# A change to a kernel

A Trainium2 kernel in raw Bass. Each change is traced through the code before it is run; then its result is given, and at the end why.

## The inputs

From the reference program:

~~~python
kernel_name = 'mk_flamingo_gated_d1_seqx_r8_4a3878'
~~~

The reference program's inputs, by name, type and shape:

~~~text
x: float32 [16, 128, 128]
ctx_1024: float32 [16, 128, 128]
g_xattn: float32 [1]
g_ffn: float32 [1]
L0_xattn_Wq: float32 [128, 128]
L0_xattn_bq: float32 [128]
L0_xattn_Wk: float32 [128, 128]
L0_xattn_bk: float32 [128]
L0_xattn_Wv: float32 [128, 128]
L0_xattn_bv: float32 [128]
L0_xattn_Wo: float32 [128, 128]
L0_xattn_bo: float32 [128]
L0_ffn_gate_w: float32 [128, 8]
L0_ffn_gate_b: float32 [8]
L0_ffn_w1: float32 [8, 128, 512]
L0_ffn_b1: float32 [8, 512]
L0_ffn_w2: float32 [8, 512, 128]
L0_ffn_b2: float32 [8, 128]
~~~

## The kernel

This version passes the check below. Parts that the changes do not touch are left out, as marked.

~~~python
import numpy as np
import concourse.bass as bass
from concourse import mybir
from contextlib import ExitStack
SEQS, QLEN, D = 16, 128, 128
HEADS, HD = 16, 8
EXPERTS, HID = 8, 512
TOKENS = SEQS * QLEN
P = 128
CHUNK = 4
CT = CHUNK * QLEN
CHUNKS = SEQS // CHUNK
PAIRS = HEADS // 2
TERMS = 6
SLOTS = 8
HALVES = 2
ROWS = 64
RING = 2
NPART = 3
VW = HD + 1
VZ = 2 * VW
HC = HID // P
CAP = TOKENS + P
TILES = TOKENS // P + EXPERTS - 1
XW = D + EXPERTS
RW = 144
SCALE_AT, SHIFT_AT, TOKEN_AT = XW, XW + 1, XW + 2
WROW = HID + HC * D + HC
WARM = 10
EPS = 1e-5
GROUP = CHUNK
GROUPS = SEQS // GROUP
EARLY = -(-((SEQS - GROUP) * QLEN - EXPERTS * (P - 1)) // P)
LATE = TILES - EARLY
FIRST_PACK = (("wk", D), ("bk", 1), ("wq", D), ("bq", 1), ("ident", P), ("bv", 1))
VALUE_PACK = (("wv", D),)
LATE_PACK = (("wo", D), ("wog", EXPERTS), ("gate_w", EXPERTS), ("centre", P), ("wo_rows", D), ("bo_col", 1),
             ("expert_no", EXPERTS), ("region", EXPERTS), ("upto", EXPERTS * EXPERTS), ("tiles_no", TILES),
             ("token_no", SEQS), ("spare", RW))
HALF_PACK = (("identb", P), ("before", P))
ROW_PACK = (("bo", D), ("bog", EXPERTS), ("gate_b", EXPERTS), ("gates", 2))
TERM_PARTS = {"q": (0, 1, 2, 0, 1, 0), "k": (0, 0, 0, 1, 1, 2)}
def build(nc, io):
    fp32, bf16 = mybir.dt.float32, mybir.dt.bfloat16
    i32, u32 = mybir.dt.int32, mybir.dt.uint32
    ALU, ACT, AX = mybir.AluOpType, mybir.ActivationFunctionType, mybir.AxisListType
    ds = bass.ds
    rows_dram = nc.dram_tensor("rows_dram", [EXPERTS * CAP + P, RW], fp32, kind="Internal").ap()
    with ExitStack() as ctx:
        def sb(name, shape, dt=fp32):
            return ctx.enter_context(nc.sbuf_tensor(name, shape, dt))
        def sem(name):
            return ctx.enter_context(nc.semaphore(name))
# ... lines 54 to 56 left out
        def field(pack, fields, name, width=None):
            at = 0
            for n, w in fields:
                if n == name:
                    return packs[pack][:, at:at + (width or w)]
                at += w
        wk, bk, wq, bq, ident, bv = (field("first", FIRST_PACK, n) for n, _ in FIRST_PACK)
        wv = field("value", VALUE_PACK, "wv")
        wox = field("late", LATE_PACK, "wo", XW)
        (_, wog, gate_w, centre, wo_rows, bo_col, expert_no, region, upto, tiles_no, token_no, spare) = (
            field("late", LATE_PACK, n) for n, _ in LATE_PACK)
        upto = upto.rearrange("p (e f) -> p e f", e=EXPERTS)
        token_no = token_no.bitcast(i32)
        identb, before = (field("half", HALF_PACK, n) for n, _ in HALF_PACK)
        box = field("row", ROW_PACK, "bo", XW)
        _, bog, gate_b, gate_in = (field("row", ROW_PACK, n) for n, _ in ROW_PACK)
        gates = sb("gates", [P, 2])
# ... lines 74 to 76 left out
        b2g = sb("b2g", [P, EXPERTS, D])
        x = sb("x", [P, SEQS, XW])
        routed = sb("routed", [P, SEQS, RW])
# ... lines 80 to 90 left out
        stack = {n: sb(f"{n}_stack", [P, CHUNKS, PAIRS, CT], bf16) for n in "qk"}
# ... lines 92 to 106 left out
        earlier = [sb(f"earlier{g}", [P, EXPERTS], bf16) for g in range(GROUPS)]
# ... lines 108 to 112 left out
        done = sb("done", [P, EXPERTS + 1])
        tab8 = sb("tab8", [P, EXPERTS, EXPERTS])
        past = sb("past", [P, LATE, EXPERTS])
        tile_e, tile_r, tile_at = (sb(n, [P, LATE]) for n in ("tile_e", "tile_r", "tile_at"))
        first_at = sb("first_at", [P, 1])
        tab = sb("tab", [1, 2 * TILES], i32)
        pad_rows = sb("pad_rows", [1, EXPERTS], i32)
        R = 6
        assert EARLY < R
        spaces = {n: stack[n][:, 0:3, :, :].rearrange("p c g t -> p (c g t)").bitcast(fp32) for n in "qk"}
        used = {"q": 0, "k": 0}
        def take(n, place_):
            used[place_] += n
            assert used[place_] <= spaces[place_].shape[-1]
            return spaces[place_][:, used[place_] - n:used[place_]]
        wexp = sb("wexp", [P, EXPERTS, WROW])
        w1cur = [take(HID + HC, "q") for u in range(R)]
        rows = [take(RW, "q") for u in range(R)]
        scaled = [take(D, "q") for u in range(R)]
        rowsT = [take(P, "q") for u in range(R)]
        hidT = [take(HC * P, "k").rearrange("p (c t) -> p c t", c=HC) for u in range(R)]
        result = [take(D, "k") for u in range(R)]
        pairs = [ctx.enter_context(nc.psum_tensor(f"pair{i}", [P, 2 * CT], fp32)) for i in range(3)]
        act_bank, dve_bank = (ctx.enter_context(nc.psum_tensor(f"bank{i}", [P, CT], fp32)) for i in (6, 7))
        bank = [pair[:, k * CT:(k + 1) * CT] for pair in pairs for k in range(2)]
# ... lines 138 to 144 left out
        ranks = dve_bank[:, 424:424 + (GROUP + 1) * EXPERTS].rearrange("p (t e) -> p t e", e=EXPERTS)
# ... lines 146 to 152 left out
        s_gates, s_spare = sem("gates_ready"), sem("spare_stored")
# ... lines 154 to 172 left out
            "gate_logits_shifted", "gate_exp_ready", "choice_ready", "earlier_choices_summed", "ranks_ready",
            "row_places_ready"))
        s_scat, s_scat_last = sem("first_rows_scattered"), sem("last_rows_scattered")
        s_taba, s_tabb, s_padrow, s_pad = (sem(n) for n in ("early_table_ready", "late_table_ready", "pad_rows_ready", "pads_stored"))
        s_tile = [sem(f"tile_loaded_{u}") for u in range(R)]
        s_out = [sem(f"result_stored_{u}") for u in range(R)]
        s_wexp, s_b2g, s_w1 = sem("expert_weights_loaded"), sem("b2_gated"), sem("w1_in_place")
        s_z, s_tt, s_ttc, s_up, s_ra, s_rv, s_down, s_xb2, s_res = (sem(n) for n in (
            "rows_scaled", "rows_transposed", "rowsT_ready", "hidden_ready", "relu_by_act", "relu_by_dve",
            "expert_out_ready", "rows_with_b2_ready", "result_ready"))
        class Order:
            def __init__(self, eng, s):
                self.eng, self.sem, self.n = eng, s, 0
            def after(self, ins):
                self.n += 1
                ins.then_inc(self.sem, 1)
                self.eng.wait_ge(self.sem, self.n)
        def wait(eng, s, value):
            if value > 0:
                eng.wait_ge(s, value)
        def chunk(c):
            return slice(c * CHUNK, (c + 1) * CHUNK)
        def tok(u):
            return slice(u * QLEN, (u + 1) * QLEN)
        def seq_of(n):
            return n // CHUNK, tok(n % CHUNK)
        ALL_STACK = 16 * TERMS
        LAG_MT, LAG_S2, LAG_PV, LAG_HT = 1, 2, 3, 4
        STEPS = SEQS + LAG_HT
        FRONT_K, FRONT_Q, FRONT_G = {1: 2, 4: 3}, {2: 2, 5: 3}, {3: 2, 6: 3}
        MOMENTS = {8: 0, 12: 1, 16: 2}
        CHOOSE, WEIGH, PLACE = {9: 0, 13: 1, 17: 2}, {9: 0, 13: 1, 17: 2}, {10: 0, 14: 1, 18: 2}
        def items(n):
            return [n - lag if 0 <= n - lag < SEQS else None for lag in (0, LAG_MT, LAG_S2, LAG_PV, LAG_HT)]
# ... lines 207 to 221 left out
        def front_bank(n, c):
            if c < 2:
                return bank[{"k": (0, 3), "q": (2, 5)}[n][c]]
            return bank[2 * home[n, c, 0]]
        def turned_bank(c):
            return bank[(1, 4)[c]] if c < 2 else bank[2 * home["k", c, 0] + 1]
        def value_bank(c):
            return bank[(6, 7)[c]] if c < 2 else bank[2 * home["q", c, 0] + 1]
        def group(g):
            return slice(g * GROUP, (g + 1) * GROUP)
        def pad(eng, e):
            first = eng.value_load(pad_rows[0:1, e:e + 1], min_val=0, max_val=EXPERTS * CAP)
            eng.dma_start(rows_dram[ds(first, P), :], spare).then_inc(s_pad, 16)
        def out_place(t):
            if t < EARLY - 1:
                return bank[6][:, t * D:(t + 1) * D]
            return bank[5 + (t - EARLY + 1) % 2][:, 0:D]
        PADS_SP = 5
        block = ctx.enter_context(nc.Block())
        @block.sync
        def _(sp):
            def load_x(c):
                sp.dma_start(x[:, chunk(c), 0:D], io["x"][:, chunk(c), :]).then_inc(s_xin[c], 16)
            def load_ctx(c):
                sp.dma_start(ctxT[:, c * CT:(c + 1) * CT], io["ctxT"][:, c * CT:(c + 1) * CT]).then_inc(s_cin[c], 16)
            def slots(c):
                zeros = io["zeros"].to_broadcast([2 * HD, PAIRS * CT])
                for n, slot, source in (("k", 6, io["minus"]), ("k", 7, zeros), ("q", 6, zeros), ("q", 7, zeros)):
                    sp.dma_start(stack[n][slot:P:SLOTS, c].rearrange("r g t -> r (g t)"), source).then_inc(s_slots[c], 16)
# ... lines 251 to 260 left out
            def fill_lower(n, c):
                fill(n, c, 1)
                fill(n, c, 2)
# ... lines 264 to 284 left out
            for m in range(SEQS):
# ... lines 286 to 290 left out
                if m == 11:
                    sp.dma_start(b2g[:, :, :].rearrange("p e d -> p (e d)"), io["b2"].to_broadcast([P, EXPERTS * D])).then_inc(s_b2, 16)
                    sp.wait_ge(s_late, 16)
                    sp.dma_start(rows_dram[EXPERTS * CAP:EXPERTS * CAP + P, :], spare).then_inc(s_spare, 16)
                if m >= SEQS - EXPERTS:
                    e = m - (SEQS - EXPERTS)
                    sp.dma_start(wexp[:, e, :], io["wexp"][e * P:(e + 1) * P, :]).then_inc(s_wexp, 16)
            def load_tile(t):
                first = sp.value_load(tab[0:1, TILES + t:TILES + t + 1], min_val=0, max_val=EXPERTS * CAP)
                wait(sp, s_out[t % R], 16 * (t // R))
                sp.dma_start(rows[t % R], rows_dram[ds(first, P), :]).then_inc(s_tile[t % R], 16)
            sp.wait_ge(s_taba, 1)
            sp.wait_ge(s_scat, 16 * (SEQS - GROUP))
            for t in range(EARLY):
                load_tile(t)
            sp.wait_ge(s_padrow, 1)
            for e in range(PADS_SP):
                pad(sp, e)
            sp.wait_ge(s_tabb, 1)
            sp.wait_ge(s_spare, 16)
            sp.wait_ge(s_pad, 16 * EXPERTS)
            sp.wait_ge(s_scat_last, 16 * GROUP)
            for t in range(EARLY, TILES):
                load_tile(t)
            for u in range(R):
                sp.wait_ge(s_out[u], 16 * len(range(u, TILES, R)))
        @block.gpsimd
        def _(pool):
            order = Order(pool, s_pool)
            G = nc.gpsimd
# ... lines 321 to 325 left out
            def powers(c):
                pool.wait_ge(s_veps, c + 1)
                order.after(G.tensor_tensor(rstd[:, chunk(c)], veps[:, chunk(c)], power[:, chunk(c)], ALU.pow))
                order.after(G.tensor_tensor(shift[:, chunk(c)], mv[:, chunk(c), 0], rstd[:, chunk(c)], ALU.mult))
                order.after(G.tensor_scalar(shift[:, chunk(c)], shift[:, chunk(c)], -1.0, 0.0, ALU.mult, ALU.add))
                G.tensor_tensor(std[:, chunk(c)], veps[:, chunk(c)], rstd[:, chunk(c)], ALU.mult).then_inc(s_shift1, 1)
            def normalise(c):
                wait(pool, s_xt, c - RING + 1)
                for b in range(CHUNK):
                    at = c * CHUNK + b
                    ins = G.tensor_scalar(xn[c % RING][:, b, :], x[:, at, 0:D], rstd[:, at:at + 1], shift[:, at:at + 1],
                                          ALU.mult, ALU.add)
                ins.then_inc(s_xn["pool"], 1)
# ... lines 339 to 353 left out
            def powers2(g):
                pool.wait_ge(s_veps2, g + 1)
                G.tensor_tensor(rstd2[:, group(g)], veps2[:, group(g)], power[:, group(g)], ALU.pow).then_inc(s_rstd2, 1)
# ... lines 357 to 364 left out
            def scatter(seqs):
                for t in seqs:
                    pool.wait_ge(s_routed, t // GROUP + 1)
                    pool.indirect_dma_start(rows_dram, bass.IndirectOffsetOnAxis(ap=rowpos[:, t:t + 1], axis=0),
                                            routed[:, t, :], None).then_inc(s_scat if t < SEQS - GROUP else s_scat_last, 16)
# ... lines 370 to 421 left out
            powers2(3)
            scatter((12, 13, 14, 15))
            for t in range(TILES):
                pool.wait_ge(s_res, t + 1)
                pool.indirect_dma_start(io["out"], bass.IndirectOffsetOnAxis(
                    ap=rows[t % R][:, TOKEN_AT:TOKEN_AT + 1].bitcast(u32), axis=0), result[t % R], None,
                    bounds_check=TOKENS - 1, oob_is_err=False).then_inc(s_out[t % R], 16)
        @block.scalar
        def _(act):
            A = nc.scalar.activation
            act.dma_start(packs["first"][:, :], io["first"]).then_inc(s_first, 16)
            act.dma_start(ctxT[:, 0:CT], io["ctxT"][:, 0:CT]).then_inc(s_cin[0], 16)
            act.wait_ge(s_ones, 1)
# ... lines 435 to 440 left out
            def high(n, c):
                act.wait_ge(s_proj[n], c + 1)
                if c >= RING:
                    act.wait_ge(s_stack[n][c - RING], ALL_STACK)
                A(part[n][c % RING][:, 0, :], front_bank(n, c), ACT.Identity, bias=bk if n == "k" else bq)\
                    .then_inc(s_high[n], 1)
            def middle(n):
                act.wait_ge(s_rest[n], 1)
                A(part[n][0][:, 1, :], rest[n][0][:, :], ACT.Copy).then_inc(s_mid[n], 1)
            def turn_out(c):
                act.wait_ge(s_xt, c + 1)
                wait(act, s_xg, c - RING + 1)
                A(xnT[c % RING][:, :], turned_bank(c), ACT.Copy).then_inc(s_xtc, 1)
# ... lines 454 to 482 left out
            def exponent(s, t):
                if t == 0:
                    wait(act, s_pv, s - 1)
                act.wait_ge(s_s2, HALVES * s + t + 1)
                A(probs[s % 2][:, t].rearrange("p h g q -> p (h g q)"), pairs[home["shifted", s, t]][:, :], ACT.Exp,
                  scale=HD ** -0.5).then_inc(s_exp, 1)
            def gate_exp(g):
                act.wait_ge(s_shift, g + 1)
                A(escore[:, group(g), :], shifted[:, group(g), :], ACT.Exp).then_inc(s_gexp, 1)
            for n in range(STEPS):
# ... lines 493 to 520 left out
                if n in CHOOSE:
                    gate_exp(CHOOSE[n])
            def copy_w1(t):
                e = act.value_load(tab[0:1, t:t + 1], min_val=0, max_val=EXPERTS - 1)
                A(w1cur[t % R], wexp[:, ds(e, 1), HC * D:WROW].rearrange("p a w -> p (a w)"), ACT.Copy).then_inc(s_w1, 1)
            def scale_rows(t):
                act.wait_ge(s_tile[t % R], 16 * (t // R + 1))
                wait(act, s_tt, t - R + 1)
                A(scaled[t % R], rows[t % R][:, 0:D], ACT.Identity, bias=rows[t % R][:, SHIFT_AT:SHIFT_AT + 1],
                  scale=rows[t % R][:, SCALE_AT:SCALE_AT + 1]).then_inc(s_z, 1)
            def turn_rows(t):
                act.wait_ge(s_tt, t + 1)
                wait(act, s_up, t - R + 1)
                A(rowsT[t % R], bank[0][:, 0:P], ACT.Copy).then_inc(s_ttc, 1)
            def relu(t):
                act.wait_ge(s_up, t + 1)
                wait(act, s_down, t - R + 1)
                for c in range(HC if t < EARLY else HC - 1):
                    ins = A(hidT[t % R][:, c, :], bank[1 + t % 2][:, c * P:(c + 1) * P], ACT.Relu,
                            bias=w1cur[t % R][:, HID + c:HID + c + 1])
                ins.then_inc(s_ra, 1)
            act.wait_ge(s_taba, 1)
            act.wait_ge(s_wexp, 16 * EXPERTS)
            for t in range(EARLY):
                copy_w1(t)
            gate_exp(GROUPS - 1)
            act.wait_ge(s_padrow, 1)
            for e in range(PADS_SP, EXPERTS):
                pad(act, e)
            scale_rows(0)
            for t in range(TILES + 1):
                if t + 1 < TILES:
                    scale_rows(t + 1)
                if t < TILES:
                    turn_rows(t)
                if t >= 1:
                    relu(t - 1)
        @block.vector
        def _(dve):
            order = Order(dve, s_chain)
            V = nc.vector
            V.memset(onesb[:, :], 1.0).then_inc(s_ones, 1)
            V.memset(qst[:, 0].rearrange("p g t -> p (g t)").bitcast(fp32), 0.0).then_inc(s_clear["q"], 1)
            for g in range(GROUPS):
                V.memset(chosenb[g][:, GROUP, :], 0.0)
            V.memset(done[:, EXPERTS:EXPERTS + 1], 0.0)
            V.memset(routed[:, :, SCALE_AT:RW], 0.0)
            def first_stats(c):
                dve.wait_ge(s_xin[c], 16)
                for b in range(c * CHUNK, (c + 1) * CHUNK):
                    ins = V.bn_stats(stats[:, b, :], x[:, b, 0:D])
                order.after(ins)
                for b in range(c * CHUNK, (c + 1) * CHUNK):
                    ins = V.bn_aggr(mv[:, b, :], stats[:, b, :])
                order.after(ins)
                V.tensor_scalar(veps[:, chunk(c)], mv[:, chunk(c), 1], EPS, None, ALU.add).then_inc(s_veps, 1)
            def take_rest(n, c):
                dve.wait_ge(s_high[n], c + 1)
                wait(dve, s_low[n], c - RING + 1)
                V.scalar_tensor_tensor(out=rest[n][c % RING][:, :], in0=front_bank(n, c), scalar=bk if n == "k" else bq,
                                       in1=part[n][c % RING][:, 0, :], op0=ALU.add, op1=ALU.subtract).then_inc(s_rest[n], 1)
            def low_part(n):
                dve.wait_ge(s_mid[n], 1)
                V.tensor_tensor(part[n][0][:, 2, :], rest[n][0][:, :], part[n][0][:, 1, :], ALU.subtract).then_inc(s_low[n], 1)
            def x_gate(c, where):
                V.tensor_tensor(x[:, chunk(c), D:XW], where.rearrange("p (t e) -> p t e", e=EXPERTS),
                                std[:, chunk(c)].unsqueeze(2).to_broadcast([P, CHUNK, EXPERTS]), ALU.mult).then_inc(s_xg, 1)
# ... lines 588 to 599 left out
            first_stats(3)
            take_rest("q", 1)
            dve.wait_ge(s_late, 16)
            V.tensor_copy(routed[:, :, TOKEN_AT:TOKEN_AT + 1].bitcast(i32).rearrange("p t o -> p (t o)"), token_no)
            dve.wait_ge(s_gwp, 1)
            V.tensor_copy(gwc[:, :], bank[1][:, 0:EXPERTS]).then_inc(s_gwc, 1)
            dve.wait_ge(s_gox, 1)
# ... lines 607 to 621 left out
            def moments(j):
                dve.wait_ge(s_x1, j + 1)
                V.bn_stats(stats2[:, j, :], routed[:, j, 0:D]).then_inc(s_st2, 1)
            def gather_moments(j):
                dve.wait_ge(s_st2, j + 1)
                V.bn_aggr(mv2[:, j, :], stats2[:, j, :]).then_inc(s_ag2, 1)
            def second_veps(g):
                dve.wait_ge(s_ag2, GROUP * (g + 1))
                V.tensor_scalar(veps2[:, group(g)], mv2[:, group(g), 1], EPS, None, ALU.add).then_inc(s_veps2, 1)
            GE = [P, GROUP, EXPERTS]
            def wide(a):
                return a.unsqueeze(2).to_broadcast(GE)
            def all_rows(a):
                return a.unsqueeze(1).to_broadcast(GE)
# ... lines 636 to 670 left out
            def to_places(g):
                of = group(g)
                order.after(V.tensor_tensor(hit[:, of, :], ranks[:, 0:GROUP, :], all_rows(region), ALU.add))
                if g == GROUPS - 1:
                    V.tensor_tensor(pad_rows[:, :], region[0:1, :], ranks[0:1, GROUP, :], ALU.add).then_inc(s_padrow, 1)
                if g >= GROUPS - 2:
                    V.tensor_scalar(count_i[:, :], ranks[:, GROUP, :], float(P - 1 if g == GROUPS - 1 else 0), None, ALU.add)
                order.after(V.tensor_tensor(hit[:, of, :], hit[:, of, :], chosenb[g][:, 0:GROUP, :], ALU.mult))
                order.after(V.reduce_sum(place[:, of], hit[:, of, :], axis=AX.X))
                V.tensor_copy(rowpos[:, of], place[:, of]).then_inc(s_routed, 1)
            E88 = [P, EXPERTS, EXPERTS]
            def past_ends(tiles, of_each):
                shape = [P, tiles, EXPERTS]
                order.after(V.tensor_tensor(tab8[:, :, :], upto, of_each.unsqueeze(1).to_broadcast(E88), ALU.mult))
                order.after(V.reduce_sum(ends[:, :], tab8[:, :, :], axis=AX.X))
                order.after(V.tensor_tensor(past[:, 0:tiles, :], ends[:, :].unsqueeze(1).to_broadcast(shape),
                                            tiles_no[:, 0:tiles].unsqueeze(2).to_broadcast(shape), ALU.is_le))
                order.after(V.reduce_sum(tile_e[:, 0:tiles], past[:, 0:tiles, :], axis=AX.X))
                order.after(V.tensor_tensor(past[:, 0:tiles, :], past[:, 0:tiles, :],
                                            adjust[:, :].unsqueeze(1).to_broadcast(shape), ALU.mult))
                order.after(V.reduce_sum(tile_r[:, 0:tiles], past[:, 0:tiles, :], axis=AX.X))
            def early_table():
                order.after(V.tensor_scalar(count_i[:, :], count_i[:, :], 7, None, ALU.arith_shift_right))
                order.after(V.tensor_copy(full[:, :], count_i[:, :]))
                order.after(V.tensor_scalar(adjust[:, :], full[:, :], -float(P), float(CAP), ALU.mult, ALU.add))
                past_ends(EARLY, full[:, :])
                V.tensor_scalar(tab[:, 0:EARLY], tile_e[0:1, 0:EARLY], float(EXPERTS - 1), None, ALU.min)
                V.scalar_tensor_tensor(out=tab[:, TILES:TILES + EARLY], in0=tiles_no[0:1, 0:EARLY], scalar=float(P),
                                       in1=tile_r[0:1, 0:EARLY], op0=ALU.mult, op1=ALU.add).then_inc(s_taba, 1)
                order.after(V.tensor_tensor(behind[:, :], full[:, :], ends[:, :], ALU.subtract))
                order.after(V.tensor_scalar(behind[:, :], behind[:, :], float(EARLY), 0.0, ALU.add, ALU.max))
                order.after(V.tensor_tensor(done[:, 0:EXPERTS], behind[:, :], full[:, :], ALU.min))
                order.after(V.tensor_tensor(behind[:, :], done[:, 1:EXPERTS + 1], done[:, 0:EXPERTS], ALU.subtract))
                V.tensor_scalar(first_at[:, :], done[:, 0:1], float(P), None, ALU.mult)
            def late_table():
                order.after(V.tensor_scalar(count_i[:, :], count_i[:, :], 7, None, ALU.arith_shift_right))
                order.after(V.tensor_copy(left[:, :], count_i[:, :]))
                order.after(V.tensor_tensor(left[:, :], left[:, :], done[:, 0:EXPERTS], ALU.subtract))
                order.after(V.tensor_tensor(adjust[:, :], behind[:, :], left[:, :], ALU.subtract))
                order.after(V.tensor_scalar(adjust[:, :], adjust[:, :], float(P), float(CAP), ALU.mult, ALU.add))
                past_ends(LATE, left[:, :])
                order.after(V.tensor_scalar(tile_at[:, :], tiles_no[:, 0:LATE], float(P), first_at[:, 0:1], ALU.mult, ALU.add))
                order.after(V.tensor_tensor(tile_r[:, :], tile_at[:, :], tile_r[:, :], ALU.add))
                V.tensor_scalar(tab[:, EARLY:TILES], tile_e[0:1, :], float(EXPERTS - 1), None, ALU.min)
                V.tensor_scalar(tab[:, TILES + EARLY:2 * TILES], tile_r[0:1, :], float(EXPERTS * CAP), None, ALU.min)\
                 .then_inc(s_tabb, 1)
            for n in range(STEPS):
                q, m, s, v, h = items(n)
                j = n - LAG_HT - 1
# ... lines 720 to 764 left out
            weigh(GROUPS - 1)
            dve.wait_ge(s_rank, GROUPS)
            to_places(GROUPS - 1)
            late_table()
            def copy_w1(t):
                e = dve.value_load(tab[0:1, t:t + 1], min_val=0, max_val=EXPERTS - 1)
                wait(dve, s_up, t - R + 1)
                wait(dve, s_ra, t - R + 1)
                V.tensor_copy(w1cur[t % R], wexp[:, ds(e, 1), HC * D:WROW].rearrange("p a w -> p (a w)")).then_inc(s_w1, 1)
            def add_b2(t):
                e = dve.value_load(tab[0:1, t:t + 1], min_val=0, max_val=EXPERTS - 1)
                dve.wait_ge(s_tile[t % R], 16 * (t // R + 1))
                wait(dve, s_out[t % R], 16 * (t // R))
                V.tensor_tensor(result[t % R], rows[t % R][:, 0:D], b2g[:, ds(e, 1), :].rearrange("p a d -> p (a d)"), ALU.add)\
                 .then_inc(s_xb2, 1)
            def relu(t):
                dve.wait_ge(s_up, t + 1)
                dve.wait_ge(s_w1, t + 1)
                c = HC - 1
                V.tensor_scalar(hidT[t % R][:, c, :], bank[3 + t % 2][:, 0:P], w1cur[t % R][:, HID + c:HID + c + 1], 0.0,
                                ALU.add, ALU.max).then_inc(s_rv, 1)
            def add_out(t):
                dve.wait_ge(s_down, max(t + 1, EARLY - 1))
                dve.wait_ge(s_xb2, t + 1)
                V.scalar_tensor_tensor(out=result[t % R], in0=out_place(t), scalar=gates[:, 1:2], in1=result[t % R],
                                       op0=ALU.mult, op1=ALU.add).then_inc(s_res, 1)
            dve.wait_ge(s_tabb, 1)
            dve.wait_ge(s_b2g, 1)
            dve.wait_ge(s_w1, EARLY)
            copy_w1(EARLY)
            for t in range(EARLY):
                add_b2(t)
            for t in range(EARLY):
                add_out(t)
            for t in range(EARLY, TILES + 2):
                if t + 1 < TILES:
                    copy_w1(t + 1)
                if t < TILES:
                    add_b2(t)
                if EARLY <= t - 1 < TILES:
                    relu(t - 1)
                if EARLY <= t - 2 < TILES:
                    add_out(t - 2)
        @block.tensor
        def _(pe):
            M, T = nc.tensor.matmul, nc.tensor.transpose
            def project_k(c):
                pe.wait_ge(s_cin[c], 16)
                M(front_bank("k", c), wk, ctxT[:, c * CT:(c + 1) * CT], start=True, stop=True).then_inc(s_proj["k"], 1)
            def turn_x(c):
                for t in range(CHUNK):
                    ins = T(turned_bank(c)[:, t * P:(t + 1) * P], xn[c % RING][:, t, :], ident)
                ins.then_inc(s_xt, 1)
            def project_q(c):
                pe.wait_ge(s_xtc, c + 1)
                M(front_bank("q", c), wq, xnT[c % RING][:, :], start=True, stop=True).then_inc(s_proj["q"], 1)
            def project_v(c):
                for b in range(CHUNK):
                    at = c * CHUNK + b
                    ins = M(value_bank(c)[:, b * D:(b + 1) * D], ctxT[:, at * QLEN:(at + 1) * QLEN], wv, start=True, stop=True)
                ins.then_inc(s_v, 1)
            def gate_of_x(c, where):
                for b in range(CHUNK):
                    ins = M(where[:, b * EXPERTS:(b + 1) * EXPERTS], xnT[c % RING][:, tok(b)], gate_w, start=True, stop=True)
                return ins
# ... lines 830 to 853 left out
            def rows64(hp):
                return slice(ROWS * hp, ROWS * (hp + 1))
# ... lines 856 to 972 left out
            def turn_rows(t):
                pe.wait_ge(s_z, t + 1)
                wait(pe, s_ttc, t)
                T(bank[0][:, 0:P], scaled[t % R], ident).then_inc(s_tt, 1)
            def up(t):
                pe.wait_ge(s_ttc, t + 1)
                pe.wait_ge(s_w1, t + 1)
                wait(pe, s_ra, t - 1)
                wait(pe, s_rv, t - 1 - EARLY)
                for c in range(HC):
                    out = bank[1 + t % 2][:, c * P:(c + 1) * P] if t < EARLY or c < HC - 1 else bank[3 + t % 2][:, 0:P]
                    ins = M(out, w1cur[t % R][:, c * P:(c + 1) * P], rowsT[t % R], start=True, stop=True)
                ins.then_inc(s_up, 1)
            def down(t):
                e = pe.value_load(tab[0:1, t:t + 1], min_val=0, max_val=EXPERTS - 1)
                if t >= EARLY:
                    pe.wait_ge(s_res, t - 1)
                    pe.wait_ge(s_rv, t - EARLY + 1)
                pe.wait_ge(s_ra, t + 1)
                for c in range(HC):
                    ins = M(out_place(t), hidT[t % R][:, c, :], wexp[:, ds(e, 1), c * D:(c + 1) * D].rearrange("p a d -> p (a d)"),
                            start=c == 0, stop=c == HC - 1)
                ins.then_inc(s_down, 1)
            for t in range(TILES + 2):
                if t == EARLY:
                    pe.wait_ge(s_tabb, 1)
                if t < TILES:
                    turn_rows(t)
                if 1 <= t < TILES + 1:
                    up(t - 1)
                if t >= 2:
                    down(t - 2)
def kernel(x, ctx_1024, g_xattn, g_ffn, L0_xattn_Wq, L0_xattn_bq, L0_xattn_Wk, L0_xattn_bk, L0_xattn_Wv, L0_xattn_bv,
           L0_xattn_Wo, L0_xattn_bo, L0_ffn_gate_w, L0_ffn_gate_b, L0_ffn_w1, L0_ffn_b1, L0_ffn_w2, L0_ffn_b2):
    import concourse.bacc as bacc
    from concourse.bass_utils import run_bass_kernel_spmd
    import ml_dtypes
    a = {k: np.asarray(v) for k, v in dict(
        x=x, ctx=ctx_1024, wq=L0_xattn_Wq, bq=L0_xattn_bq, wk=L0_xattn_Wk, bk=L0_xattn_bk, wv=L0_xattn_Wv,
        bv=L0_xattn_bv, wo=L0_xattn_Wo, bo=L0_xattn_bo, gw=L0_ffn_gate_w, gb=L0_ffn_gate_b, w1=L0_ffn_w1,
        b1=L0_ffn_b1, w2=L0_ffn_w2, b2=L0_ffn_b2, gx=g_xattn, gf=g_ffn).items()}
    def by_parity(w):
        return w.reshape(PAIRS, 2, HD, -1).transpose(1, 2, 0, 3).reshape(D, -1)
    f, e = np.float32, np.arange(EXPERTS)
    spare = np.zeros((P, RW), f)
    spare[:, TOKEN_AT] = np.full(P, TOKENS, np.int32).view(f)
    minus = np.zeros((2 * HD, PAIRS * CT), ml_dtypes.bfloat16)
    minus[0:2 * HD:4] = -1
    values = {
        "wq": by_parity(a["wq"]).T, "wk": by_parity(a["wk"]).T, "wv": a["wv"].T, "wo": a["wo"].T,
        "wog": np.zeros((D, EXPERTS), f), "wo_rows": a["wo"], "bo_col": a["bo"][:, None], "bog": np.zeros((1, EXPERTS), f),
        "centre": (np.eye(D) - np.full((D, D), 1 / D)).astype(f),
        "bq": by_parity(a["bq"]), "bk": by_parity(a["bk"]), "bv": a["bv"][:, None], "bo": a["bo"][None],
        "gates": np.concatenate([a["gx"], a["gf"]])[None], "gate_w": a["gw"], "gate_b": a["gb"][None],
        "ident": np.eye(P, dtype=f), "identb": np.eye(P, dtype=ml_dtypes.bfloat16),
        "before": np.triu(np.ones((P, P)), 1).astype(ml_dtypes.bfloat16),
        "expert_no": np.tile(e.astype(f), (P, 1)), "region": np.tile((e * CAP).astype(f), (P, 1)),
        "upto": np.tile((e[None, :] <= e[:, None]).astype(f).reshape(1, -1), (P, 1)),
        "tiles_no": np.tile(np.arange(TILES, dtype=f), (P, 1)),
        "token_no": (np.arange(SEQS)[None, :] * P + np.arange(P)[:, None]).astype(np.int32).view(f),
        "spare": spare,
    }
    arrays = {
        **{n: np.concatenate([values[k] for k, _ in fields], axis=1)
           for n, fields in (("first", FIRST_PACK), ("value", VALUE_PACK), ("late", LATE_PACK), ("half", HALF_PACK), ("row", ROW_PACK))},
        "zeros": np.zeros((1, PAIRS * CT), ml_dtypes.bfloat16), "minus": minus, "b2": a["b2"].reshape(1, -1),
        "x": a["x"].transpose(1, 0, 2), "ctxT": a["ctx"].transpose(2, 0, 1).reshape(D, TOKENS),
        "wexp": np.concatenate([a["w2"].reshape(EXPERTS, HC, P, D).transpose(0, 2, 1, 3).reshape(EXPERTS, P, HC * D), a["w1"],
                                a["b1"].reshape(EXPERTS, HC, P).transpose(0, 2, 1)], axis=2).reshape(EXPERTS * P, WROW),
    }
    nc = bacc.Bacc("TRN2", target_bir_lowering=False, num_devices=1)
    io, feed = {}, {}
    for name, v in arrays.items():
        v = np.ascontiguousarray(v)
        feed[f"in_{name}"] = v
        io[name] = nc.dram_tensor(f"in_{name}", v.shape, mybir.dt.from_np(v.dtype), kind="ExternalInput").ap()
    io["out"] = nc.dram_tensor("out", [TOKENS, D], mybir.dt.float32, kind="ExternalOutput").ap()
    build(nc, io)
    r = run_bass_kernel_spmd(nc, [feed], core_ids=[0])
    return r.results[0]["out"].reshape(SEQS, QLEN, D)
~~~

## The check

Each version is built for the chip and then run in the instruction-level simulator with its race detector on. The run must end, and the outputs must be finite and agree with the reference within bounds. A version can fail by a data race, a semaphore race, a deadlock, NaN or inf, wrong values, a read of memory that it has not written, or a refusal by the build. The simulator fills memory that was never written with NaN and refuses most reads of bytes that still belong to an earlier tile.

## Change 1, to the kernel above

~~~diff
--- before.py
+++ after.py
@@ -113,13 +113,14 @@
         done = sb("done", [P, EXPERTS + 1])
         tab8 = sb("tab8", [P, EXPERTS, EXPERTS])
         past = sb("past", [P, LATE, EXPERTS])
-        tile_e, tile_r, tile_at = (sb(n, [P, LATE]) for n in ("tile_e", "tile_r", "tile_at"))
+        tile_e, tile_r, tile_at, tile_end = (sb(n, [P, LATE]) for n in ("tile_e", "tile_r", "tile_at", "tile_end"))
+        limit, limit_step = sb("limit", [P, EXPERTS + 1]), sb("limit_step", [P, EXPERTS])
+        past_limit = sb("past_limit", [P, LATE, EXPERTS])
         first_at = sb("first_at", [P, 1])
         tab = sb("tab", [1, 2 * TILES], i32)
-        pad_rows = sb("pad_rows", [1, EXPERTS], i32)
-        R = 6
+        R, LOADS = 6, 12
         assert EARLY < R
-        spaces = {n: stack[n][:, 0:3, :, :].rearrange("p c g t -> p (c g t)").bitcast(fp32) for n in "qk"}
+        spaces = {n: stack[n][:, :, :, :].rearrange("p c g t -> p (c g t)").bitcast(fp32) for n in "qk"}
         used = {"q": 0, "k": 0}
         def take(n, place_):
             used[place_] += n
@@ -127,11 +128,11 @@
             return spaces[place_][:, used[place_] - n:used[place_]]
         wexp = sb("wexp", [P, EXPERTS, WROW])
         w1cur = [take(HID + HC, "q") for u in range(R)]
-        rows = [take(RW, "q") for u in range(R)]
+        rows = [take(RW, "q") for t in range(TILES)]
         scaled = [take(D, "q") for u in range(R)]
         rowsT = [take(P, "q") for u in range(R)]
         hidT = [take(HC * P, "k").rearrange("p (c t) -> p c t", c=HC) for u in range(R)]
-        result = [take(D, "k") for u in range(R)]
+        result = [take(D, "k") for t in range(TILES)]
         pairs = [ctx.enter_context(nc.psum_tensor(f"pair{i}", [P, 2 * CT], fp32)) for i in range(3)]
         act_bank, dve_bank = (ctx.enter_context(nc.psum_tensor(f"bank{i}", [P, CT], fp32)) for i in (6, 7))
         bank = [pair[:, k * CT:(k + 1) * CT] for pair in pairs for k in range(2)]
@@ -173,9 +174,9 @@
             "gate_logits_shifted", "gate_exp_ready", "choice_ready", "earlier_choices_summed", "ranks_ready",
             "row_places_ready"))
         s_scat, s_scat_last = sem("first_rows_scattered"), sem("last_rows_scattered")
-        s_taba, s_tabb, s_padrow, s_pad = (sem(n) for n in ("early_table_ready", "late_table_ready", "pad_rows_ready", "pads_stored"))
-        s_tile = [sem(f"tile_loaded_{u}") for u in range(R)]
-        s_out = [sem(f"result_stored_{u}") for u in range(R)]
+        s_taba, s_tabb = sem("early_table_ready"), sem("late_table_ready")
+        s_tile = [sem(f"tile_loaded_{u}") for u in range(LOADS)]
+        s_out = sem("results_stored")
         s_wexp, s_b2g, s_w1 = sem("expert_weights_loaded"), sem("b2_gated"), sem("w1_in_place")
         s_z, s_tt, s_ttc, s_up, s_ra, s_rv, s_down, s_xb2, s_res = (sem(n) for n in (
             "rows_scaled", "rows_transposed", "rowsT_ready", "hidden_ready", "relu_by_act", "relu_by_dve",
@@ -229,14 +230,10 @@
             return bank[(6, 7)[c]] if c < 2 else bank[2 * home["q", c, 0] + 1]
         def group(g):
             return slice(g * GROUP, (g + 1) * GROUP)
-        def pad(eng, e):
-            first = eng.value_load(pad_rows[0:1, e:e + 1], min_val=0, max_val=EXPERTS * CAP)
-            eng.dma_start(rows_dram[ds(first, P), :], spare).then_inc(s_pad, 16)
         def out_place(t):
             if t < EARLY - 1:
                 return bank[6][:, t * D:(t + 1) * D]
             return bank[5 + (t - EARLY + 1) % 2][:, 0:D]
-        PADS_SP = 5
         block = ctx.enter_context(nc.Block())
         @block.sync
         def _(sp):
@@ -291,29 +288,26 @@
                 if m == 11:
                     sp.dma_start(b2g[:, :, :].rearrange("p e d -> p (e d)"), io["b2"].to_broadcast([P, EXPERTS * D])).then_inc(s_b2, 16)
                     sp.wait_ge(s_late, 16)
+                    fronts = rows_dram[0:EXPERTS * CAP, :].rearrange("(e r) w -> r e w", r=CAP)[0:P]
+                    sp.dma_start(fronts, spare.unsqueeze(1).to_broadcast([P, EXPERTS, RW])).then_inc(s_spare, 16)
                     sp.dma_start(rows_dram[EXPERTS * CAP:EXPERTS * CAP + P, :], spare).then_inc(s_spare, 16)
                 if m >= SEQS - EXPERTS:
                     e = m - (SEQS - EXPERTS)
                     sp.dma_start(wexp[:, e, :], io["wexp"][e * P:(e + 1) * P, :]).then_inc(s_wexp, 16)
             def load_tile(t):
                 first = sp.value_load(tab[0:1, TILES + t:TILES + t + 1], min_val=0, max_val=EXPERTS * CAP)
-                wait(sp, s_out[t % R], 16 * (t // R))
-                sp.dma_start(rows[t % R], rows_dram[ds(first, P), :]).then_inc(s_tile[t % R], 16)
+                wait(sp, s_z, t - LOADS + 1)
+                sp.dma_start(rows[t], rows_dram[ds(first, P), :]).then_inc(s_tile[t % LOADS], 16)
             sp.wait_ge(s_taba, 1)
             sp.wait_ge(s_scat, 16 * (SEQS - GROUP))
             for t in range(EARLY):
                 load_tile(t)
-            sp.wait_ge(s_padrow, 1)
-            for e in range(PADS_SP):
-                pad(sp, e)
             sp.wait_ge(s_tabb, 1)
-            sp.wait_ge(s_spare, 16)
-            sp.wait_ge(s_pad, 16 * EXPERTS)
+            sp.wait_ge(s_spare, 32)
             sp.wait_ge(s_scat_last, 16 * GROUP)
             for t in range(EARLY, TILES):
                 load_tile(t)
-            for u in range(R):
-                sp.wait_ge(s_out[u], 16 * len(range(u, TILES, R)))
+            sp.wait_ge(s_out, 16 * TILES)
         @block.gpsimd
         def _(pool):
             order = Order(pool, s_pool)
@@ -424,8 +418,8 @@
             for t in range(TILES):
                 pool.wait_ge(s_res, t + 1)
                 pool.indirect_dma_start(io["out"], bass.IndirectOffsetOnAxis(
-                    ap=rows[t % R][:, TOKEN_AT:TOKEN_AT + 1].bitcast(u32), axis=0), result[t % R], None,
-                    bounds_check=TOKENS - 1, oob_is_err=False).then_inc(s_out[t % R], 16)
+                    ap=rows[t][:, TOKEN_AT:TOKEN_AT + 1].bitcast(u32), axis=0), result[t], None,
+                    bounds_check=TOKENS - 1, oob_is_err=False).then_inc(s_out, 16)
         @block.scalar
         def _(act):
             A = nc.scalar.activation
@@ -524,10 +518,10 @@
                 e = act.value_load(tab[0:1, t:t + 1], min_val=0, max_val=EXPERTS - 1)
                 A(w1cur[t % R], wexp[:, ds(e, 1), HC * D:WROW].rearrange("p a w -> p (a w)"), ACT.Copy).then_inc(s_w1, 1)
             def scale_rows(t):
-                act.wait_ge(s_tile[t % R], 16 * (t // R + 1))
+                act.wait_ge(s_tile[t % LOADS], 16 * (t // LOADS + 1))
                 wait(act, s_tt, t - R + 1)
-                A(scaled[t % R], rows[t % R][:, 0:D], ACT.Identity, bias=rows[t % R][:, SHIFT_AT:SHIFT_AT + 1],
-                  scale=rows[t % R][:, SCALE_AT:SCALE_AT + 1]).then_inc(s_z, 1)
+                A(scaled[t % R], rows[t][:, 0:D], ACT.Identity, bias=rows[t][:, SHIFT_AT:SHIFT_AT + 1],
+                  scale=rows[t][:, SCALE_AT:SCALE_AT + 1]).then_inc(s_z, 1)
             def turn_rows(t):
                 act.wait_ge(s_tt, t + 1)
                 wait(act, s_up, t - R + 1)
@@ -543,18 +537,17 @@
             act.wait_ge(s_wexp, 16 * EXPERTS)
             for t in range(EARLY):
                 copy_w1(t)
-            gate_exp(GROUPS - 1)
-            act.wait_ge(s_padrow, 1)
-            for e in range(PADS_SP, EXPERTS):
-                pad(act, e)
-            scale_rows(0)
-            for t in range(TILES + 1):
-                if t + 1 < TILES:
-                    scale_rows(t + 1)
-                if t < TILES:
-                    turn_rows(t)
-                if t >= 1:
-                    relu(t - 1)
+                if t == 1:
+                    gate_exp(GROUPS - 1)
+            for first, last in ((0, EARLY), (EARLY, TILES)):
+                scale_rows(first)
+                for t in range(first, last + 1):
+                    if t + 1 < last:
+                        scale_rows(t + 1)
+                    if t < last:
+                        turn_rows(t)
+                    if t > first:
+                        relu(t - 1)
         @block.vector
         def _(dve):
             order = Order(dve, s_chain)
@@ -564,6 +557,7 @@
             for g in range(GROUPS):
                 V.memset(chosenb[g][:, GROUP, :], 0.0)
             V.memset(done[:, EXPERTS:EXPERTS + 1], 0.0)
+            V.memset(limit[:, EXPERTS:EXPERTS + 1], float(EXPERTS * CAP + P))
             V.memset(routed[:, :, SCALE_AT:RW], 0.0)
             def first_stats(c):
                 dve.wait_ge(s_xin[c], 16)
@@ -672,7 +666,7 @@
                 of = group(g)
                 order.after(V.tensor_tensor(hit[:, of, :], ranks[:, 0:GROUP, :], all_rows(region), ALU.add))
                 if g == GROUPS - 1:
-                    V.tensor_tensor(pad_rows[:, :], region[0:1, :], ranks[0:1, GROUP, :], ALU.add).then_inc(s_padrow, 1)
+                    V.tensor_tensor(limit[:, 0:EXPERTS], region, ranks[:, GROUP, :], ALU.add)
                 if g >= GROUPS - 2:
                     V.tensor_scalar(count_i[:, :], ranks[:, GROUP, :], float(P - 1 if g == GROUPS - 1 else 0), None, ALU.add)
                 order.after(V.tensor_tensor(hit[:, of, :], hit[:, of, :], chosenb[g][:, 0:GROUP, :], ALU.mult))
@@ -686,6 +680,8 @@
                 order.after(V.tensor_tensor(past[:, 0:tiles, :], ends[:, :].unsqueeze(1).to_broadcast(shape),
                                             tiles_no[:, 0:tiles].unsqueeze(2).to_broadcast(shape), ALU.is_le))
                 order.after(V.reduce_sum(tile_e[:, 0:tiles], past[:, 0:tiles, :], axis=AX.X))
+                if tiles == LATE:
+                    V.tensor_tensor(past_limit[:, :, :], past[:, :, :], limit_step[:, :].unsqueeze(1).to_broadcast(shape), ALU.mult)
                 order.after(V.tensor_tensor(past[:, 0:tiles, :], past[:, 0:tiles, :],
                                             adjust[:, :].unsqueeze(1).to_broadcast(shape), ALU.mult))
                 order.after(V.reduce_sum(tile_r[:, 0:tiles], past[:, 0:tiles, :], axis=AX.X))
@@ -695,14 +691,15 @@
                 order.after(V.tensor_scalar(adjust[:, :], full[:, :], -float(P), float(CAP), ALU.mult, ALU.add))
                 past_ends(EARLY, full[:, :])
                 V.tensor_scalar(tab[:, 0:EARLY], tile_e[0:1, 0:EARLY], float(EXPERTS - 1), None, ALU.min)
-                V.scalar_tensor_tensor(out=tab[:, TILES:TILES + EARLY], in0=tiles_no[0:1, 0:EARLY], scalar=float(P),
-                                       in1=tile_r[0:1, 0:EARLY], op0=ALU.mult, op1=ALU.add).then_inc(s_taba, 1)
+                order.after(V.tensor_scalar(tile_at[:, 0:EARLY], tiles_no[:, 0:EARLY], float(P), float(P), ALU.mult, ALU.add))
+                V.tensor_tensor(tab[:, TILES:TILES + EARLY], tile_at[0:1, 0:EARLY], tile_r[0:1, 0:EARLY], ALU.add).then_inc(s_taba, 1)
                 order.after(V.tensor_tensor(behind[:, :], full[:, :], ends[:, :], ALU.subtract))
                 order.after(V.tensor_scalar(behind[:, :], behind[:, :], float(EARLY), 0.0, ALU.add, ALU.max))
                 order.after(V.tensor_tensor(done[:, 0:EXPERTS], behind[:, :], full[:, :], ALU.min))
                 order.after(V.tensor_tensor(behind[:, :], done[:, 1:EXPERTS + 1], done[:, 0:EXPERTS], ALU.subtract))
-                V.tensor_scalar(first_at[:, :], done[:, 0:1], float(P), None, ALU.mult)
+                V.tensor_scalar(first_at[:, :], done[:, 0:1], float(P), float(P), ALU.mult, ALU.add)
             def late_table():
+                V.tensor_tensor(limit_step[:, :], limit[:, 1:EXPERTS + 1], limit[:, 0:EXPERTS], ALU.subtract)
                 order.after(V.tensor_scalar(count_i[:, :], count_i[:, :], 7, None, ALU.arith_shift_right))
                 order.after(V.tensor_copy(left[:, :], count_i[:, :]))
                 order.after(V.tensor_tensor(left[:, :], left[:, :], done[:, 0:EXPERTS], ALU.subtract))
@@ -711,8 +708,10 @@
                 past_ends(LATE, left[:, :])
                 order.after(V.tensor_scalar(tile_at[:, :], tiles_no[:, 0:LATE], float(P), first_at[:, 0:1], ALU.mult, ALU.add))
                 order.after(V.tensor_tensor(tile_r[:, :], tile_at[:, :], tile_r[:, :], ALU.add))
+                order.after(V.reduce_sum(tile_end[:, :], past_limit[:, :, :], axis=AX.X))
+                order.after(V.tensor_scalar(tile_end[:, :], tile_end[:, :], limit[:, 0:1], -float(P), ALU.add, ALU.add))
                 V.tensor_scalar(tab[:, EARLY:TILES], tile_e[0:1, :], float(EXPERTS - 1), None, ALU.min)
-                V.tensor_scalar(tab[:, TILES + EARLY:2 * TILES], tile_r[0:1, :], float(EXPERTS * CAP), None, ALU.min)\
+                V.tensor_tensor(tab[:, TILES + EARLY:2 * TILES], tile_r[0:1, :], tile_end[0:1, :], ALU.min)\
                  .then_inc(s_tabb, 1)
             for n in range(STEPS):
                 q, m, s, v, h = items(n)
@@ -766,16 +765,14 @@
             dve.wait_ge(s_rank, GROUPS)
             to_places(GROUPS - 1)
             late_table()
-            def copy_w1(t):
+            def with_expert(t, copy):
                 e = dve.value_load(tab[0:1, t:t + 1], min_val=0, max_val=EXPERTS - 1)
-                wait(dve, s_up, t - R + 1)
-                wait(dve, s_ra, t - R + 1)
-                V.tensor_copy(w1cur[t % R], wexp[:, ds(e, 1), HC * D:WROW].rearrange("p a w -> p (a w)")).then_inc(s_w1, 1)
-            def add_b2(t):
-                e = dve.value_load(tab[0:1, t:t + 1], min_val=0, max_val=EXPERTS - 1)
-                dve.wait_ge(s_tile[t % R], 16 * (t // R + 1))
-                wait(dve, s_out[t % R], 16 * (t // R))
-                V.tensor_tensor(result[t % R], rows[t % R][:, 0:D], b2g[:, ds(e, 1), :].rearrange("p a d -> p (a d)"), ALU.add)\
+                if copy:
+                    wait(dve, s_up, t - R + 1)
+                    wait(dve, s_ra, t - R + 1)
+                    V.tensor_copy(w1cur[t % R], wexp[:, ds(e, 1), HC * D:WROW].rearrange("p a w -> p (a w)")).then_inc(s_w1, 1)
+                dve.wait_ge(s_tile[t % LOADS], 16 * (t // LOADS + 1))
+                V.tensor_tensor(result[t], rows[t][:, 0:D], b2g[:, ds(e, 1), :].rearrange("p a d -> p (a d)"), ALU.add)\
                  .then_inc(s_xb2, 1)
             def relu(t):
                 dve.wait_ge(s_up, t + 1)
@@ -786,25 +783,22 @@
             def add_out(t):
                 dve.wait_ge(s_down, max(t + 1, EARLY - 1))
                 dve.wait_ge(s_xb2, t + 1)
-                V.scalar_tensor_tensor(out=result[t % R], in0=out_place(t), scalar=gates[:, 1:2], in1=result[t % R],
+                V.scalar_tensor_tensor(out=result[t], in0=out_place(t), scalar=gates[:, 1:2], in1=result[t],
                                        op0=ALU.mult, op1=ALU.add).then_inc(s_res, 1)
             dve.wait_ge(s_tabb, 1)
             dve.wait_ge(s_b2g, 1)
             dve.wait_ge(s_w1, EARLY)
-            copy_w1(EARLY)
             for t in range(EARLY):
-                add_b2(t)
+                with_expert(t, False)
             for t in range(EARLY):
                 add_out(t)
-            for t in range(EARLY, TILES + 2):
-                if t + 1 < TILES:
-                    copy_w1(t + 1)
+            for t in range(EARLY, TILES + 3):
                 if t < TILES:
-                    add_b2(t)
-                if EARLY <= t - 1 < TILES:
-                    relu(t - 1)
+                    with_expert(t, True)
                 if EARLY <= t - 2 < TILES:
-                    add_out(t - 2)
+                    relu(t - 2)
+                if EARLY <= t - 3 < TILES:
+                    add_out(t - 3)
         @block.tensor
         def _(pe):
             M, T = nc.tensor.matmul, nc.tensor.transpose
@@ -993,15 +987,16 @@
                     ins = M(out_place(t), hidT[t % R][:, c, :], wexp[:, ds(e, 1), c * D:(c + 1) * D].rearrange("p a d -> p (a d)"),
                             start=c == 0, stop=c == HC - 1)
                 ins.then_inc(s_down, 1)
-            for t in range(TILES + 2):
-                if t == EARLY:
+            for first, last in ((0, EARLY), (EARLY, TILES)):
+                for t in range(first, last + 2):
+                    if t < last:
+                        turn_rows(t)
+                    if first < t <= last:
+                        up(t - 1)
+                    if t >= first + 2:
+                        down(t - 2)
+                if first == 0:
                     pe.wait_ge(s_tabb, 1)
-                if t < TILES:
-                    turn_rows(t)
-                if 1 <= t < TILES + 1:
-                    up(t - 1)
-                if t >= 2:
-                    down(t - 2)
 def kernel(x, ctx_1024, g_xattn, g_ffn, L0_xattn_Wq, L0_xattn_bq, L0_xattn_Wk, L0_xattn_bk, L0_xattn_Wv, L0_xattn_bv,
            L0_xattn_Wo, L0_xattn_bo, L0_ffn_gate_w, L0_ffn_gate_b, L0_ffn_w1, L0_ffn_b1, L0_ffn_w2, L0_ffn_b2):
     import concourse.bacc as bacc
@@ -1026,7 +1021,7 @@
         "gates": np.concatenate([a["gx"], a["gf"]])[None], "gate_w": a["gw"], "gate_b": a["gb"][None],
         "ident": np.eye(P, dtype=f), "identb": np.eye(P, dtype=ml_dtypes.bfloat16),
         "before": np.triu(np.ones((P, P)), 1).astype(ml_dtypes.bfloat16),
-        "expert_no": np.tile(e.astype(f), (P, 1)), "region": np.tile((e * CAP).astype(f), (P, 1)),
+        "expert_no": np.tile(e.astype(f), (P, 1)), "region": np.tile((e * CAP + P).astype(f), (P, 1)),
         "upto": np.tile((e[None, :] <= e[:, None]).astype(f).reshape(1, -1), (P, 1)),
         "tiles_no": np.tile(np.arange(TILES, dtype=f), (P, 1)),
         "token_no": (np.arange(SEQS)[None, :] * P + np.arange(P)[:, None]).astype(np.int32).view(f),
~~~

### Trace

**Step 1. Hunks in order.**
- Buffers: adds `tile_end`, `limit`, `limit_step`, `past_limit`; drops `pad_rows`. `spaces` covers all four chunks. `rows` and `result` get one slot per tile. `LOADS = 12`.
- Semaphores: drops `s_padrow` and `s_pad`; twelve `s_tile`; one `s_out`.
- `pad` and `PADS_SP` go; SP stores `fronts` once. `load_tile` waits on `s_z`.
- Pool scatters from `rows[t]` and `result[t]`.
- ACT: `gate_exp(3)` moves between weight copies; the tile loop splits at EARLY.
- DVE: `limit`, table arithmetic, `with_expert`, and later `relu`/`add_out`.
- PE: split loop, with the `s_tabb` wait between the parts.
- Host: `region` becomes `e * CAP + P`.

**Step 2. Does the carved space fit?** CAP = 2176, TILES = 23, EARLY = 5, LATE = 18. Each stack has 4*8*512 bf16 = 8192 fp32 columns. q: 6*516 + 23*144 + 768 + 768 = 7944. k: 3072 + 23*128 = 6016. Both asserts hold. The other growth is about 0.7 KiB, too small to sum.

**Step 3. Is chunk 3 of the q stack still live when reused?** Columns from 6144 hold the end of `rows[21]`, `rows[22]`, `scaled` and `rowsT`. ACT writes `scaled` and `rowsT` after its step loop, whose exponents waited `s_s2` up to 32. PE matmuls complete in order, so the score reads are finished. `rows[21]` loads after `wait(sp, s_z, 10)`, which follows the same ACT work. The bodies of `scores` and `shifted_scores` are left out; the printed wait on their final semaphore value carries the order. `rows[5..20]` load after `s_tabb`, which DVE raises after consuming group 3's gate exponent. k uses only chunks 0 to 2.

**Step 4. Do places and fronts collide?** Expert e's tokens occupy e*2176+128+rank, at most e*2176+2175. Fronts occupy e*2176 to e*2176+127. They are disjoint, and the largest scattered row is 17407. The `fronts` view is [128, 8, 144], matching the broadcast source with a contiguous last dimension. Both spare DMAs use `s_spare`; the only printed wait is 32, their full sum, so partial completions cannot satisfy it.

**Step 5. Early table.** `tile_at` = 128t + 128 and `tile_r` = sum of (CAP - 128*full), giving e*CAP + 128 + 128*(t - ends). The floors sum to at least ceil(520/128) = 5, so these five tiles are full and come from the first 12 sequences. `s_scat >= 192` covers their rows. `order.after` separates the `tile_at` write from its read.

**Step 6. Late table.** The start is e*CAP + 128*done[e] + 128 + 128*(j - ends). `tile_end` telescopes to limit[e] - 128 = e*CAP + count. A non-final tile lies below that and is unchanged. With count = 200, the second start becomes min(e*CAP+256, e*CAP+200), covering ranks 72 to 199. With count = 50, it covers 78 front rows and ranks 0 to 49. Past all experts, limit[8] - 128 = 17408, the stored spare block. Front tokens are 2048, which `bounds_check=TOKENS - 1` drops. All numbers are below 2^24, hence exact.

**Step 7. Who writes the new table operands?** `limit[:, 8]` is memset at the start. `limit[:, 0:8]` is written in `to_places(3)` with one PSUM input, followed by ordered instructions. `limit_step` precedes many ordered DVE operations before its read. `past_limit` reads `past` before the in-place product, with no wait between the two. The reduction waits through later chain completions. `tile_end` has a [P,1] pointer and an immediate, legal for VectorE.

**Step 8. Reuse of `s_tile`.** Tiles 0 and 12 share a semaphore. Load 12 waits `s_z >= 1`, raised by `scale_rows(0)` after ACT saw 16. The increments are ordered, so none of load 12's can help reach 16. DVE may check 16 later, but the value is already there. Its wait for tile 12 is 32. There are no mixed partial counts.

**Step 9. PE now runs up(4), down(3) and down(4) before `s_tabb`: is a bank still in use?** down(4) writes bank 5. Its data depend on ACT work after `gate_exp(3)`, which waited `s_shift >= 4`, late in DVE's attention work. DVE's later printed PSUM read is `ranks`, in bank 7. `choose` and `weigh` are left out and are not guessed at. down(5) writes bank 6 after `s_res >= 4`; down(6) writes bank 5 after `s_res >= 5`.

**Step 10. Progress.** The early part needs five ACT copies, `s_ra` 5 and `s_down` 5; none needs `s_tabb`. DVE iteration 5 supplies `s_w1` 6; up(5) raises `s_up` 6; iteration 7 runs relu(5), and iteration 8 runs with_expert(8), relu(6), add_out(5). down(7) needs `s_res` 6, supplied by iteration 8. For middle tile t, down(t) needs relu(t) in iteration t+2, preceded only by add_out(t-2) and smaller waits. The last trips: relu(22) at 24, add_out(22) at 25, down(22) at PE t=24. `s_out` reaches 368.

**Step 11. Ring reuse.** Weight copy t waits `s_up` and `s_ra` at t-5; DVE's relu(t-6) ran at iteration t-4. DVE writes `hidT` slot t after add_out(t-6), hence after down(t-6). up(t) waits `s_rv` through relu(t-2) before reusing bank 3 or 4. No slot is overwritten early.

**Step 12. Duplicate outputs.** The shifted final tile of step 6 repeats tokens: count 200 computes ranks 72 to 127 twice. Pool waits only `s_res` between output scatters, so two DMAs can write one `out` row unordered; the Trainium skill's DMA page says a shared queue does not order them. Both carry the same token's result, up to rounding between ACT's and DVE's relu, and neither accumulates. Values are safe either way. As a strict address race this remains open. The passing version already leaves scatters into `rows_dram` unordered with early register-addressed loads, which touch different actual rows; that rules out whole-tensor flagging but does not settle exact overlap.

**Step 13. Weighing.** Space, tables, slots and progress all trace through. The riskiest new access is the repeated write of `out` rows; its contents agree, but no line orders it, so a data race is the main alternative. The riskiest reuse, chunk 3 of the q stack, is closed by `act.wait_ge(s_s2, HALVES * s + t + 1)`. The forecast is a pass, with reserve for the duplicate scatter.

Verdict before the run: it passes the check (chance of passing: 69 in 100).

### Result

The version failed with a data race.

~~~text
RaceCondition: Single-core race (core 0)
WRITE(out) without proper synchronization with prior op WRITE(out) that updates results_stored to 112, but this WRITE only waited on results_stored >= 0. Both are SDMA packets (numbered per (queue, engine) ring, over the whole run, in the order their producers registered them): prior is packet #22 on SWDGE queue 0 (qPoolDynamic) engine 2; current is packet #23 on SWDGE queue 0 (qPoolDynamic) engine 0: different SDMA engines of one queue, and nothing but a waited semaphore orders packets across engines. Remedy: wait the earlier DMA's semaphore before issuing the later one, or keep every packet  [cut]
Prior Instruction I-824 :  PL DMACopy out=[dt.float32@out_set:[[128, 2048], [1, 128]]] in=[dt.float32@k_stack_set+3840:[[8192, 128], [1, 128]], dt.uint32@q_stack_set+4098:[[8192, 128], [1, 1]], R[Pool_val_2047_822]] queue=qPoolDynamic mode=Copy oob_is_err=False cce_op=AluOpType.bypass single_packet=False ant_dge_precooked=False  update:S[results_stored]+=16
Current Instruction I-828 :  PL DMACopy out=[dt.float32@out_set:[[128, 2048], [1, 128]]] in=[dt.float32@k_stack_set+3968:[[8192, 128], [1, 128]], dt.uint32@q_stack_set+4242:[[8192, 128], [1, 1]], R[Pool_val_2047_826]] queue=qPoolDynamic mode=Copy oob_is_err=False cce_op=AluOpType.bypass single_packet=False ant_dge_precooked=False  update:S[results_stored]+=16
~~~

## Trying a fix

Step 12 left this open. Columns 4098 and 3840 identify tile 6, whose scatter raises `results_stored` to 112; 4242 and 3968 identify tile 7. Pool must wait for every earlier output before each late scatter, since a shifted tile can also repeat an early one. The remedy line is cut.

~~~diff
--- before.py
+++ after.py
@@ -418,4 +418,6 @@
             for t in range(TILES):
                 pool.wait_ge(s_res, t + 1)
+                if t >= EARLY:
+                    pool.wait_ge(s_out, 16 * t)
                 pool.indirect_dma_start(io["out"], bass.IndirectOffsetOnAxis(
                     ap=rows[t][:, TOKEN_AT:TOKEN_AT + 1].bitcast(u32), axis=0), result[t], None,
~~~

Before late tile t, exactly t scatters have been issued, so 16 * t is their full sum and no later increment can help reach it. The five early tiles name distinct tokens and stay free. Each wait depends only on DMAs already issued, so no cycle arises, and SP still waits for 368. What remains is a fault in the late tiles that the stop at tile 7 hid; the traced load, slot and bank orders make that unlikely. Chance of passing: 90 in 100.

The patched version passed the check.

The pass confirms that waiting for the earlier outputs orders the repeated writes; the patched version was not run on a chip. The patch cures the fault but gives up overlap among late scatters, even between experts that share no row. "Pool must wait for every earlier output" is too strong: the overlapping writes need the order, and waiting `16 * t` on the shared `s_out` covers them. No other printed place needs mending.

## Why change 1 failed

The rule that decides the case is in the message and on the Trainium skill's DMA page: across DMA engines, a shared queue does not order two writes; a waited semaphore does. `wait_ge(s_res, t + 1)` orders a scatter after its own result, not after the scatter before it. The passing kernel kept tiles at disjoint 128-row steps, padded by `spare`, so each `out` row was named once.

On a chip both copies come from the same row, expert and formula, and neither accumulates, so either order likely leaves the right value; not run.

The trace in hindsight. Step 12 reached the exact pair, then left it open: "Values are safe either way" and "does not settle exact overlap". Step 13 then forecast a pass. The check lists a data race as a failure of its own, so equal contents could not close it. The printed code sufficed: step 6 had already worked out the overlap, and no wait on `s_out` stood in Pool's loop.

The row ranges of step 6, on which the overlap rests, hold. The patched version's pass showed no second fault behind the first.

To carry over. When a change lets neighbouring tiles reread the same rows and scatter them by stored index, check that each destination row is written once or that the earlier scatter's semaphore is waited. Equal values do not close a race under this check.
